# A change to a kernel

A Trainium2 kernel in raw Bass. Each change is traced through the code before it is run; then its result is given, and at the end why.

## The inputs

From the reference program:

~~~python
kernel_name = 'mk_adj_ffn_d1_adj_r2_4d13cf'
~~~

The reference program's inputs, by name, type and shape:

~~~text
x: float32 [16, 512, 128]
adj: float32 [512, 512]
L0_gnn_alpha_train: float32 [512]
L0_gnn_w: float32 [128, 128]
L0_gnn_d: float32 [128]
L0_gnn_fc_in_w: float32 [128, 128]
L0_gnn_fc_in_b: float32 [128]
L0_ffn_router_w: float32 [8, 128]
L0_ffn_w1: float32 [8, 341, 128]
L0_ffn_w2: float32 [8, 128, 341]
L0_ffn_w3: float32 [8, 341, 128]
~~~

## The kernel

This version passes the check below. Parts that the changes do not touch are left out, as marked.

~~~python
from contextlib import ExitStack
from math import comb
import numpy as np
import concourse.bass as bass
from concourse import mybir
F32 = mybir.dt.float32
F16 = mybir.dt.float16
U32 = mybir.dt.uint32
I32 = mybir.dt.int32
ALU = mybir.AluOpType
ACT = mybir.ActivationFunctionType
AX = mybir.AxisListType.X
P = 128
D = 128
N = 512
NC = N // P
NB = 16
TOKENS = NB * N
STEPS = 8
DT = 1.0 / STEPS
EPS = 1e-5
GB = 4
NG = NB // GB
GT = GB * NC
E = 8
HID = 341
HC = 3
SLOT = 256
CAP = TOKENS + SLOT
DUMMY = E * CAP
ROWS = DUMMY + SLOT
NTILES = (2 * TOKENS + E * (SLOT - 1)) // SLOT
NTAB = 80
UNROLL = 8
FIRST = 16
ROW = D + 2
SA = [0, 10, 14, 12]
SV = [0, 6, 10]
SZ = 6
SW = 6
SU = 6
def p2(n):
    return float(2.0 ** n)
C_ID, C_IOM, C_EB, C_TOK, C_SCAN, C_BIN, C_TILE, C_ONE, C_END = np.cumsum(
# ... lines 45 to 50 left out
    tt = np.arange(GT)
# ... lines 52 to 60 left out
    pad = np.zeros((SLOT, ROW), np.uint32)
    pad[:, D] = TOKENS + np.arange(SLOT)
    return c, h, pad
def wait_apart(eng, sem, value, tiny):
    eng.wait_ge(sem, value)
    tiny()
# ... lines 67 to 69 left out
    def done(self, ins):
        self.n += 1
        return ins.then_inc(self.sem, 1)
    def wait(self):
        self.eng.wait_ge(self.sem, self.base + self.n)
    def wait_apart(self, tiny):
        wait_apart(self.eng, self.sem, self.base + self.n, tiny)
    def end(self):
        assert self.n == self.per, (self.n, self.per)
def gnn_moe_kernel(nc, x, adj, adj_t, alpha, w_t, d, fc_w, fc_b, router_t, w1_t, w3_t, w2_t, c32, c16, pad, out):
    with ExitStack() as ctx:
        def sb(name, shape, dt):
            return ctx.enter_context(nc.sbuf_tensor(name, shape, dt))
        def sem(name):
            return ctx.enter_context(nc.semaphore(name))
        slots = nc.dram_tensor("slots", (ROWS, ROW), U32, kind="Internal").ap()
        k32 = sb("k32", [P, C_END], F32)
        k16 = sb("k16", [P, 3 * P], F16)
        ident16, tri16, ones16 = k16[:, 0:P], k16[:, P:2 * P], k16[:, 2 * P:3 * P]
        ident32 = k32[:, C_ID:C_ID + P]
        X = sb("X", [P, (NB + 1) * NC, D], F32)
# ... lines 91 to 93 left out
        B = sb("B", [P, 3, 2, NC, N], F16)
# ... lines 95 to 104 left out
        XT = sb("XT", [P, 2, 2, N], F16)
        V = sb("V", [P, 2, 2, 2, N], F16)
# ... lines 107 to 110 left out
        U = sb("U", [P, 2, NC, GB * D], F16)
# ... lines 112 to 117 left out
        var2 = sb("var2", [P, 2, NC], F32)
        rstd2 = sb("rstd2", [P, 2, NC], F32)
        xn2 = sb("xn2", [P, 2, NC, D], F32)
        spare = sb("spare", [P, 3], F32)
        mhalf = sb("mhalf", [P, NC], F32)
        pay = sb("pay", [P, 2, GT, ROW], U32)
        payh = pay[:].bitcast(F16)
        payf = pay[:].bitcast(F32)
        XR = sb("XR", [P, 2, 2, NC, P], F16)
# ... lines 127 to 135 left out
        ex = sb("ex", [P, GT, E], F32)
        ssum = sb("ssum", [P, GT], F32)
        key = sb("key", [P, GT, E], F32)
        first = sb("first", [P, GT], F32)
        oh = sb("oh", [P, 2, GT, E], F32)
        rest = sb("rest", [P, GT, E], F32)
        m2 = sb("m2", [P, GT], F32)
        den = sb("den", [P, GT], F32)
        gate = sb("gate", [P, 2, GT], F32)
        M16 = sb("M16", [P, E, GT], F16)
        incl = sb("incl", [P, E, GT], F32)
        pos = sb("pos", [P, E, GT], F32)
# ... lines 148 to 151 left out
        tok = sb("tok", [P, GT], F32)
# ... lines 153 to 165 left out
        tabi = stage[:, 3 * NTAB * E + 6 * NTAB:3 * NTAB * E + 12 * NTAB].bitcast(I32).rearrange("p (a t) -> p a t", a=6)
# ... lines 167 to 174 left out
        XS = carve(UNROLL * 2 * 2 * ROW, U32, "p (r a w) -> p r a w", r=UNROLL, a=2)
        XSh, XSf = XS.bitcast(F16), XS.bitcast(F32)
# ... lines 177 to 180 left out
        Y = xn[:, :, 0:2, :]
        assert at[0] <= 3 * 2 * NC * N
        ps = ctx.enter_context(nc.psum_tensor("ps", [P, 8, 512], F32))
        psT = ps[:, 0, :].bitcast(F16).rearrange("p (h n) -> p h n", h=2)
        psR = ps[:, 7, :]
        S = {}
        def s(name):
            if name not in S:
                S[name] = sem(name)
            return S[name]
        x_rows = x.rearrange("b (k p) d -> p (b k) d", p=P)
        out_rows = out[0:TOKENS, :].rearrange("(t p) d -> p t d", p=P)
        def y_free(t, u):
            return FIRST + (32 * (t // 2) if isinstance(t, int) else 16 * t - 16 * (u % 2))
# ... lines 195 to 214 left out
        def _(sp):
# ... lines 216 to 242 left out
            sp.wait_ge(s("out_st"), 16 * NG)
            sp.wait_ge(s("table"), 1)
            for e in range(E):
                r = sp.value_load(padrow[0:1, e:e + 1], min_val=0, max_val=DUMMY - SLOT)
                sp.dma_start(slots[bass.ds(r, SLOT), :], pad).then_inc(s("pad_st"), 16)
            sp.wait_ge(s("pad_st"), 16 * E)
            sp.wait_ge(s("added1"), FIRST)
            sp.wait_ge(s("scatter"), FIRST + 16 * 2 * GT * NG)
            for t in range(UNROLL):
                r = sp.value_load(tabi[0:1, 0, t:t + 1], min_val=0, max_val=DUMMY)
                sp.dma_start(XS[:, t], slots[bass.ds(r, SLOT), :].rearrange("(p a) w -> p a w", a=2)).then_inc(s(f"xs{t}"), 16)
            with sp.Fori(1, NTILES // UNROLL) as i:
                for u in range(UNROLL):
                    sp.wait_ge(s(f"added{u % 2}"), FIRST + 16 * UNROLL * i - 16 * UNROLL + 32 * (u // 2 + 1))
                    r = sp.value_load(tabi[0:1, 0, bass.ds(i * UNROLL + u, 1)], min_val=0, max_val=DUMMY)
                    sp.dma_start(XS[:, u], slots[bass.ds(r, SLOT), :].rearrange("(p a) w -> p a w", a=2)).then_inc(s(f"xs{u}"), 16)
# ... lines 259 to 266 left out
        def _(pool):
# ... lines 268 to 272 left out
            nc.gpsimd.memset(W3[:, :, :, HID:], 0.0)
            nc.gpsimd.memset(W2[:, :, :, HC - 1, :], 0.0).then_inc(s("zero_w"), 1)
            nc.gpsimd.memset(uall[:, :, 0:1], p2(SU)).then_inc(s("u0"), 1)
            pool.wait_ge(s("zero_out"), 1)
            nc.gpsimd.dma_start(out[TOKENS:TOKENS + SLOT, :].rearrange("(a p) d -> p a d", p=P),
                                Uf[:, 0, 0:2 * D].rearrange("p (a d) -> p a d", a=2)).then_inc(s("added0"), 16)
            nc.gpsimd.dma_start(slots[DUMMY:DUMMY + P, :], pad[0:P, :]).then_inc(s("added1"), 16)
            nc.gpsimd.dma_start(slots[DUMMY + P:DUMMY + SLOT, :], pad[P:SLOT, :]).then_inc(s("scatter"), 16)
            pool.wait_ge(s("mhalf"), 1)
            def ln1_rstd(b, q):
                pool.wait_ge(s("var"), b + 1)
                nc.gpsimd.tensor_tensor(rstd[:, q], var[:, q], mhalf[:], ALU.pow).then_inc(s("rstd"), 1)
            def ln1_lo(b, q):
                pool.wait_ge(s("xn_hi"), b + 1)
                nc.gpsimd.tensor_tensor(Xh[:, q, 1], xn[:, q], Xh[:, q, 0], ALU.subtract).then_inc(s("xn_split"), 1)
            def scatters(g):
                wait_apart(pool, s("route"), g + 2, tiny)
                for k in range(2):
                    for tt in range(GT):
                        nc.gpsimd.indirect_dma_start(
                            out=slots, out_offset=bass.IndirectOffsetOnAxis(ap=idx[:, k, tt:tt + 1], axis=0),
                            in_=pay[:, k, tt, :], in_offset=None).then_inc(s("scatter"), 16)
            def ln2_rstd(g):
                for q in range(NC):
                    pool.wait_ge(s("var2"), NC * g + q + 1)
                    nc.gpsimd.tensor_tensor(rstd2[:, q % 2], var2[:, q % 2], mhalf[:], ALU.pow).then_inc(s("rstd2"), 1)
            def bias_add(b):
                pool.wait_ge(s("xn_ready"), b + 1)
                nc.gpsimd.tensor_tensor(X[:, bass.ds(b * NC, NC), :], X[:, bass.ds(b * NC, NC), :], biasf[:],
                                        ALU.add).then_inc(s("x_bias"), 1)
            ln1_rstd(0, 0)
            ln1_lo(0, 0)
            pool.wait_ge(s("bias"), 1)
            def body(g, tail):
                for j in range(GB):
                    b = g * GB + j
                    bias_add(b)
                    ln1_rstd(b + 1, (j + 1) % 2)
                    ln1_lo(b + 1, (j + 1) % 2)
                    if tail and j == 1:
                        ln2_rstd(g - 1)
                if tail:
                    scatters(g - 1)
            body(0, False)
            with pool.Fori(1, NG) as g:
                body(g, True)
            ln2_rstd(NG - 1)
            scatters(NG - 1)
            pool.wait_ge(s("table"), 1)
            pool.wait_ge(s("out_st"), 16 * NG)
            def add_tile(t, u, col):
                w0 = pool.value_load(tabi[0:1, 2, col], min_val=FIRST, max_val=32 * NTAB)
                w1 = pool.value_load(tabi[0:1, 3, col], min_val=FIRST, max_val=32 * NTAB)
                pool.wait_ge(s("added0"), w0)
                pool.wait_ge(s("added1"), w1)
                pool.wait_ge(s("tick"), NG + t)
# ... lines 329 to 339 left out
        def _(act):
# ... lines 341 to 345 left out
            def ln1_hi(b, q):
                act.wait_ge(s("xn_ready"), b + 1)
                copy(Xh[:, q, 0], xn[:, q]).then_inc(s("xn_hi"), 1)
# ... lines 349 to 353 left out
            for j in (1, 2):
                for i in range(NC):
                    act.wait_ge(s("pow_done"), (j - 1) * NC + i + 1)
                    copy(B[:, j, 0, i], ps[:, 4 + i, :], p2(SA[j + 1] - SA[1] - SA[j])).then_inc(s("pow_hi"), 1)
            def xt_evac(b, q):
                act.wait_ge(s("xt_done"), b + 1)
                copy(XT[:, q], psT).then_inc(s("xt_ready"), 1)
            def v_hi(b, q):
                for r in range(2):
                    act.wait_ge(s("v_done"), 2 * b + r + 1)
                    copy(V[:, q, 0, r], ps[:, 1 + r, :], p2(SV[r + 1] - SA[r + 1])).then_inc(s("v_hi"), 1)
            def z_hi(b, j, cs):
                for c in cs:
                    act.wait_ge(s("z_done"), NC * b + c + 1)
                    z = ps[:, 3 + c % 2, 0:3 * D]
                    copy(Z2[:, 0, c, j, :], z[:, 0:D], p2(-SZ))
                    copy(Z1[:, c, j, :], z[:, D:2 * D], p2(-SZ)).then_inc(s("z_hi"), 1)
            def u_hi(g):
                for i in range(NC):
                    act.wait_ge(s("u_full"), NC * g + i + 1)
                    copy(U[:, 0, i], Uf[:, i % 2]).then_inc(s("u_hi"), 1)
            def ln2_hi(g):
                for q in range(NC):
                    act.wait_ge(s("xn2_ready"), NC * g + q + 1)
                    copy(payh[:, 0, q * GB:(q + 1) * GB, 0:D], xn2[:, q % 2]).then_inc(s("xn2_hi"), 1)
                    act.wait_ge(s("xn2_lo"), NC * g + q + 1)
                    copy(payh[:, 1, q * GB:(q + 1) * GB, 0:2 * D],
                         payh[:, 0, q * GB:(q + 1) * GB, 0:2 * D]).then_inc(s("pay_x"), 1)
            def rt_evac(g, q):
                act.wait_ge(s("rt_done"), NC * g + q + 1)
                copy(XR[:, q % 2].rearrange("p h t n -> p (h t n)"), ps[:, 5 + q % 2, :].bitcast(F16)).then_inc(s("rt_ready"), 1)
            def expo(g):
                act.wait_ge(s("dl_ready"), g + 1)
                nc.scalar.activation(ex[:], dl[:], ACT.Exp, scale=p2(-SW)).then_inc(s("ex_ready"), 1)
            def weights(k):
                if k < 2:
                    act.wait_ge(s("in_f"), 16 * (k + 1))
                    src = stage[:, 0:E * HID].rearrange("p (e h) -> p e h", e=E)
                    copy((W1, W3)[k][:, 0, :, 0:HID], src, p2(SW)).then_inc(s("f_hi"), 1)
                else:
                    act.wait_ge(s("in_f"), 16 * (2 + HC))
                    act.wait_ge(s("zero_w"), 1)
                    for c in range(HC):
                        n = min(P, HID - c * P)
                        src = stage[0:n, c * E * D:(c + 1) * E * D].rearrange("p (e d) -> p e d", e=E)
                        ins = copy(W2[0:n, 0, :, c, :], src, p2(SW))
                    ins.then_inc(s("f_hi"), 1)
            def body(g, tail):
                for j in range(GB):
                    b = g * GB + j
                    if tail and j == 2:
                        ln2_hi(g - 1)
                    xt_evac(b, j % 2)
                    v_hi(b, j % 2)
                    if tail and j == 2:
                        rt_evac(g - 1, 0)
                        rt_evac(g - 1, 1)
                    if tail and j == 0:
                        u_hi(g - 1)
                    if j:
                        z_hi(b - 1, j - 1, (0, 1))
                    ln1_hi(b + 1, (j + 1) % 2)
                    if j:
                        z_hi(b - 1, j - 1, (2, 3))
                    if tail and j == 2:
                        rt_evac(g - 1, 2)
                        rt_evac(g - 1, 3)
                    if tail and j == 3:
                        expo(g - 1)
                    if not tail and j < 3:
                        weights(j)
                z_hi(g * GB + 3, 3, range(NC))
            body(0, False)
            with act.Fori(1, NG) as g:
                body(g, True)
            u_hi(NG - 1)
            ln2_hi(NG - 1)
            for q in range(NC):
                rt_evac(NG - 1, q)
            expo(NG - 1)
            def xt(t, q):
                act.wait_ge(s("fx_done"), t + 1)
                copy(XTf[:, q], ps[:, 6, 0:SLOT].bitcast(F16).rearrange("p (h s) -> p h s", h=2)).then_inc(s("fx_ready"), 1)
            def silu(t, q):
                for c in range(HC):
                    act.wait_ge(s("h_done"), HC * t + c + 1)
                    nc.scalar.activation(sil[:, q, c], ps[:, HC * q + c, 0:SLOT], ACT.Silu,
                                         scale=p2(-SW)).then_inc(s("sil"), 1)
            def y_out(t, u):
                act.wait_ge(s("y_done"), t + 1)
                if not (isinstance(t, int) and t < 2):
                    act.wait_ge(s(f"added{u % 2}"), y_free(t, u))
                for a in range(2):
                    ins = nc.scalar.activation(Y[:, u % 2, a], ps[:, 7, a * D:(a + 1) * D], ACT.Identity,
                                               scale=XSf[:, u, a, D + 1:D + 2])
                ins.then_inc(s("y_ready"), 1)
            tiles_loop(act, lambda t, u: xt(t, u % 2), lambda t, u: silu(t, u % 2), y_out)
        @block.vector
        def _(dve):
            v = nc.vector
# ... lines 454 to 470 left out
            def ln1_stats(b, q):
                ln_stats(lambda c: X[:, b * NC + c, :] if isinstance(b, int) else X[:, bass.ds(b * NC + c, 1), :].rearrange("p a d -> p (a d)"),
                         q, "ln1_st", b, stats, mv, var, "var")
            def ln1_norm(b, q):
                dve.wait_ge(s("rstd"), b + 1)
                for c in range(NC):
                    row = X[:, b * NC + c, :] if isinstance(b, int) else X[:, bass.ds(b * NC + c, 1), :].rearrange("p a d -> p (a d)")
                    ins = v.tensor_scalar(xn[:, q, c], row, mv[:, q, c, 0:1], rstd[:, q, c:c + 1], ALU.subtract, ALU.mult)
                ins.then_inc(s("xn_ready"), 1)
# ... lines 480 to 571 left out
            v.tensor_copy(run[:], k32[:, C_EB:C_EB + E]).then_inc(s("route"), 1)
            w.done(v.tensor_copy(tok[:], k32[:, C_TOK:C_TOK + GT]))
            w.wait()
            dve.wait_ge(s("zero_x"), 1)
            dve.wait_ge(s("zero_out"), 1)
            dve.wait_ge(s("added0"), FIRST)
            def v_lo(b, q):
                for r in range(2):
                    dve.wait_ge(s("v_hi"), 2 * b + r + 1)
                    v.scalar_tensor_tensor(V[:, q, 1, r], ps[:, 1 + r, :], p2(SV[r + 1] - SA[r + 1]), V[:, q, 0, r],
                                           ALU.mult, ALU.subtract).then_inc(s("v_split"), 1)
            def z_lo(b, j, cs):
                for c in cs:
                    if c == 0:
                        dve.wait_ge(s("x_bias"), b + 1)
                    dve.wait_ge(s("z_hi"), NC * b + c + 1)
                    z = ps[:, 3 + c % 2, 0:3 * D]
                    if isinstance(b, int):
                        row = X[:, b * NC + c, :]
                    else:
                        row = X[:, bass.ds(b * NC + c, 1), :].rearrange("p a d -> p (a d)")
                    v.scalar_tensor_tensor(row, z[:, 2 * D:3 * D], p2(-SZ), row, ALU.mult, ALU.add)
                    v.scalar_tensor_tensor(Z2[:, 1, c, j, :], z[:, 0:D], p2(-SZ), Z2[:, 0, c, j, :],
                                           ALU.mult, ALU.subtract).then_inc(s("z_split"), 1)
            def u_all(g):
                def lo(i):
                    dve.wait_ge(s("u_hi"), NC * g + i + 1)
                    v.tensor_tensor(U[:, 1, i], Uf[:, i % 2], U[:, 0, i], ALU.subtract).then_inc(s("u_lo"), 1)
                for i in range(NC):
                    dve.wait_ge(s("s2_done"), 2 * NC * g + i + 1)
                    if i >= 2:
                        dve.wait_ge(s("u_lo"), NC * g + i - 1)
                    v.scalar_tensor_tensor(Uf[:, i % 2], ps[:, 5 + i % 2, :], p2(-SA[3]), Z1[:, i].rearrange("p b d -> p (b d)"),
                                           ALU.mult, ALU.add).then_inc(s("u_full"), 1)
                    if i:
                        lo(i - 1)
                lo(NC - 1)
            def x2_chunk(g, q):
                st = Steps(dve, s("x2_steps"), g * NC + q, 1)
                dve.wait_ge(s("s2_done"), 2 * NC * g + NC + q + 1)
                rows = X[:, bass.ds(g * GT, GT), :].rearrange("p (b k) d -> p b k d", k=NC)[:, :, q, :]
                st.done(v.scalar_tensor_tensor(rows, ps[:, 5 + q % 2, :].rearrange("p (b d) -> p b d", b=GB), p2(-SA[3]), rows,
                                               ALU.mult, ALU.add))
                st.wait()
                row = lambda c: rows[:, c, :]
                ln_stats(row, q % 2, "ln2_st", g * NC + q, stats2, mv2, var2, "var2")
            def ln2_norm(g, q):
                rows = X[:, bass.ds(g * GT, GT), :].rearrange("p (b k) d -> p b k d", k=NC)[:, :, q, :]
                dve.wait_ge(s("rstd2"), NC * g + q + 1)
                for c in range(GB):
                    ins = v.tensor_scalar(xn2[:, q % 2, c], rows[:, c, :], mv2[:, q % 2, c, 0:1], rstd2[:, q % 2, c:c + 1],
                                          ALU.subtract, ALU.mult)
                ins.then_inc(s("xn2_ready"), 1)
            def ln2_lo(g, q):
                dve.wait_ge(s("xn2_hi"), NC * g + q + 1)
                v.tensor_tensor(payh[:, 0, q * GB:(q + 1) * GB, D:2 * D], xn2[:, q % 2], payh[:, 0, q * GB:(q + 1) * GB, 0:D],
                                ALU.subtract).then_inc(s("xn2_lo"), 1)
            def x2_all(g):
                for q in range(NC):
                    x2_chunk(g, q)
                    if q:
                        ln2_norm(g, q - 1)
                        ln2_lo(g, q - 1)
                ln2_norm(g, NC - 1)
                ln2_lo(g, NC - 1)
            def top2(g):
                st = Steps(dve, s("top2"), g, 15)
                dve.wait_ge(s("logits"), g + 1)
                lg = psR[:, 0:P].rearrange("p (t e) -> p t e", e=E)
                iom = k32[:, C_IOM:C_IOM + E].unsqueeze(1).to_broadcast([P, GT, E])
                wide = lambda a: a.unsqueeze(2).to_broadcast([P, GT, E])
                st.done(v.tensor_reduce(mx[:], lg, AX, ALU.max))
                st.wait()
                v.tensor_tensor(dl[:], lg, wide(mx[:]), ALU.subtract).then_inc(s("dl_ready"), 1)
                dve.wait_ge(s("dl_ready"), g + 1)
                st.done(v.scalar_tensor_tensor(key[:], dl[:], 0.0, iom, ALU.is_equal, ALU.mult))
                st.wait()
                st.done(v.tensor_reduce(first[:], key[:], AX, ALU.min))
                st.wait()
                st.done(v.tensor_tensor(oh[:, 0], key[:], wide(first[:]), ALU.is_equal))
                dve.wait_ge(s("ex_ready"), g + 1)
                v.tensor_reduce(ssum[:], ex[:], AX, ALU.add)
                st.wait()
                st.done(v.scalar_tensor_tensor(rest[:], oh[:, 0], -2.0, ex[:], ALU.mult, ALU.add))
                st.wait()
                st.done(v.tensor_reduce(m2[:], rest[:], AX, ALU.max))
                st.wait()
                st.done(v.tensor_tensor(key[:], rest[:], wide(m2[:]), ALU.is_equal))
                v.tensor_scalar(den[:], m2[:], 1.0, None, ALU.add)
                st.wait()
                st.done(v.tensor_tensor(key[:], key[:], iom, ALU.mult))
                st.wait()
                st.done(v.tensor_reduce(first[:], key[:], AX, ALU.min))
                st.wait()
                st.done(v.tensor_tensor(oh[:, 1], key[:], wide(first[:]), ALU.is_equal))
                st.wait()
                v.tensor_tensor(M16[:].rearrange("p e t -> p t e"), oh[:, 0], oh[:, 1], ALU.add).then_inc(s("mask"), 1)
                st.done(v.scalar_tensor_tensor(den[:], ssum[:], 1e-9, den[:], ALU.mult, ALU.add))
                st.wait()
                st.done(v.tensor_scalar(den[:], den[:], p2(SW), None, ALU.mult))
                st.wait()
                st.done(v.reciprocal(gate[:, 0], den[:]))
                st.wait()
                st.done(v.tensor_tensor(gate[:, 1], gate[:, 0], m2[:], ALU.mult))
                st.wait()
                v.tensor_copy(payf[:, :, :, D + 1], gate[:])
                for k in range(2):
                    v.tensor_copy(pay[:, k, :, D], tok[:])
                st.done(v.tensor_scalar(tok[:], tok[:], float(GT * P), None, ALU.add))
                st.end()
            def place(g):
                st = Steps(dve, s("place"), g, 6)
# ... lines 684 to 700 left out
                st.done(v.tensor_reduce(slotf[:].rearrange("p k t -> p (k t)"), prod[:].rearrange("p k t e -> p (k t) e"),
                                        AX, ALU.add))
                st.wait()
                v.tensor_copy(idx[:], slotf[:]).then_inc(s("route"), 1)
                st.end()
            def weights(k):
                dve.wait_ge(s("f_hi"), k + 1)
# ... lines 708 to 719 left out
            def body(g, tail):
                for j in range(GB):
                    b = g * GB + j
                    v_lo(b, j % 2)
                    if tail and j == 0:
                        u_all(g - 1)
                    if j == GB - 1:
                        if isinstance(g, int):
                            dve.wait_ge(s("in_x"), 16 * min(g + 2, NG))
                        else:
                            dve.wait_ge(s("in_x"), 16 * NG)
                    ln1_stats(b + 1, (j + 1) % 2)
                    if j:
                        z_lo(b - 1, j - 1, (0, 1))
                    ln1_norm(b + 1, (j + 1) % 2)
                    if j:
                        z_lo(b - 1, j - 1, (2, 3))
                    if tail and j == 1:
                        if tail == "loop":
                            dve.wait_ge(s("scatter"), 16 * 2 * GT * (g - 1) + FIRST)
                        x2_all(g - 1)
                    if tail and j == 3:
                        top2(g - 1)
                    if not tail and j < 3:
                        weights(j)
                if tail:
                    place(g - 1)
                z_lo(g * GB + 3, 3, (0, 1, 2, 3))
            body(0, None)
            with dve.Fori(1, NG) as g:
                body(g, "loop")
            u_all(NG - 1)
            dve.wait_ge(s("scatter"), 16 * 2 * GT * (NG - 1) + FIRST)
            x2_all(NG - 1)
            top2(NG - 1)
            place(NG - 1)
            st = Steps(dve, s("tab_steps"), 0, 14)
            first_row = k32[:, C_EB:C_EB + E]
            dve.wait_ge(s("route"), NG + 1)
            st.done(v.tensor_tensor(cnt[:, 0], run[:], first_row, ALU.subtract))
            v.tensor_copy(padrow[:], run[:])
# ... lines 761 to 795 left out
            v.tensor_scalar(tabi[:, 3], tabi[:, 4], FIRST, None, ALU.add).then_inc(s("table"), 1)
# ... lines 797 to 813 left out
        def _(pe):
# ... lines 815 to 870 left out
            def xt(b, q):
                pe.wait_ge(s("xn_split"), b + 1)
                if not (isinstance(b, int) and b < 1):
                    pe.wait_ge(s("xt_ready"), b)
                for h in range(2):
                    for c in range(NC):
                        ins = nc.tensor.transpose(psT[:, h, c * P:(c + 1) * P], Xh[:, q, h, c, :], ident16)
                ins.then_inc(s("xt_done"), 1)
            def vv(b, q):
                if not (isinstance(b, int) and b < 1):
                    pe.wait_ge(s("v_split"), 2 * b)
                for r in range(2):
                    for k in range(NC):
                        ins = passes(ps[:, 1 + r, :], lambda h: Xh[:, q, h, k, :], lambda h: B[:, r, h, k], k == 0, k == NC - 1)
                    ins.then_inc(s("v_done"), 1)
            def zz(b, q):
                pe.wait_ge(s("xt_ready"), b + 1)
                pe.wait_ge(s("v_split"), 2 * b + 2)
                for c in range(NC):
                    if not (isinstance(b, int) and b < 1 and c < 2):
                        pe.wait_ge(s("z_split"), NC * b + c - 1)
                    n = slice(c * P, (c + 1) * P)
                    for r in range(3):
                        ins = passes(ps[:, 3 + c % 2, 0:3 * D], lambda h: XT[:, q, h, n] if r == 0 else V[:, q, h, r - 1, n],
                                     lambda h: G16[:, h, r].rearrange("p i d -> p (i d)"), r == 0, r == 2)
                    ins.then_inc(s("z_done"), 1)
# ... lines 897 to 915 left out
            def rt(g, q):
                pe.wait_ge(s("xn2_lo"), NC * g + q + 1)
                if q < 2:
                    pe.wait_ge(s("x2_steps"), NC * g + q + 3)
                else:
                    pe.wait_ge(s("rt_ready"), NC * g + q - 1)
                bank = ps[:, 5 + q % 2, :].bitcast(F16)
                for h in range(2):
                    for t in range(GB):
                        ins = nc.tensor.transpose(bank[:, (h * GB + t) * P:(h * GB + t + 1) * P],
                                                  payh[:, 0, q * GB + t, h * D:(h + 1) * D], ident16)
                ins.then_inc(s("rt_done"), 1)
            def logits(g, q):
                pe.wait_ge(s("rt_ready"), NC * g + q + 1)
                if q == 0:
                    pe.wait_ge(s("route"), g + 1)
                for t in range(GB):
                    tt = q * GB + t
                    ins = passes(psR[:, tt * E:(tt + 1) * E], lambda h: XR[:, q % 2, h, t], lambda h: wr16[:, h], True, True)
                if q == NC - 1:
                    ins.then_inc(s("logits"), 1)
            def prefix(g):
                pe.wait_ge(s("mask"), g + 1)
                m = M16[:].rearrange("p e t -> p (e t)")
                mm(psR[:, P:2 * P], tri16, m, start=True, stop=True)
                mm(psR[:, 2 * P:3 * P], ones16, m, start=True, stop=True).then_inc(s("prefix"), 1)
            def body(g, tail):
                for j in range(GB):
                    b = g * GB + j
                    xt(b, j % 2)
                    vv(b, j % 2)
                    if tail and j == 0:
                        s2(g - 1, False)
                    if tail and j == 2:
                        rt(g - 1, 0)
                        rt(g - 1, 1)
                    if tail and j == 3:
                        logits(g - 1, 2)
                        logits(g - 1, 3)
                    if j:
                        zz(b - 1, (j - 1) % 2)
                    if tail and j == 1:
                        s2(g - 1, True)
                    if tail and j == 2:
                        logits(g - 1, 0)
                        logits(g - 1, 1)
                        rt(g - 1, 2)
                        rt(g - 1, 3)
                if tail:
                    prefix(g - 1)
                zz(g * GB + 3, 1)
            body(0, False)
            pe.wait_ge(s("router"), 1)
            with pe.Fori(1, NG) as g:
# ... lines 970 to 1025 left out
def kernel(x, adj, L0_gnn_alpha_train, L0_gnn_w, L0_gnn_d, L0_gnn_fc_in_w, L0_gnn_fc_in_b, L0_ffn_router_w,
# ... lines 1027 to 1030 left out
    c32, c16, pad = shape_constants()
# ... lines 1032 to 1050 left out
    args = [nc.dram_tensor(n, a.shape, mybir.dt.from_np(a.dtype), kind="ExternalInput").ap() for n, a in arrays.items()]
    out = nc.dram_tensor("out_rows", (TOKENS + SLOT, D), F32, kind="ExternalOutput").ap()
# ... lines 1053 to 1056 left out
~~~

## The check

Each version is built for the chip and then run in the instruction-level simulator with its race detector on. The run must end, and the outputs must be finite and agree with the reference within bounds. A version can fail by a data race, a semaphore race, a deadlock, NaN or inf, wrong values, a read of memory that it has not written, or a refusal by the build. The simulator fills memory that was never written with NaN and refuses most reads of bytes that still belong to an earlier tile.

## Change 1, to the kernel above

~~~diff
--- before.py
+++ after.py
@@ -33,7 +33,7 @@
 NTAB = 80
 UNROLL = 8
 FIRST = 16
-ROW = D + 2
+ROW = D + 1 + E
 SA = [0, 10, 14, 12]
 SV = [0, 6, 10]
 SZ = 6
@@ -120,7 +120,7 @@
         xn2 = sb("xn2", [P, 2, NC, D], F32)
         spare = sb("spare", [P, 3], F32)
         mhalf = sb("mhalf", [P, NC], F32)
-        pay = sb("pay", [P, 2, GT, ROW], U32)
+        pay = sb("pay", [P, GT, ROW], U32)
         payh = pay[:].bitcast(F16)
         payf = pay[:].bitcast(F32)
         XR = sb("XR", [P, 2, 2, NC, P], F16)
@@ -141,7 +141,7 @@
         rest = sb("rest", [P, GT, E], F32)
         m2 = sb("m2", [P, GT], F32)
         den = sb("den", [P, GT], F32)
-        gate = sb("gate", [P, 2, GT], F32)
+        rden = sb("rden", [P, GT], F32)
         M16 = sb("M16", [P, E, GT], F16)
         incl = sb("incl", [P, E, GT], F32)
         pos = sb("pos", [P, E, GT], F32)
@@ -285,17 +285,17 @@
             def ln1_lo(b, q):
                 pool.wait_ge(s("xn_hi"), b + 1)
                 nc.gpsimd.tensor_tensor(Xh[:, q, 1], xn[:, q], Xh[:, q, 0], ALU.subtract).then_inc(s("xn_split"), 1)
-            def scatters(g):
+            def route(g):
                 wait_apart(pool, s("route"), g + 2, tiny)
-                for k in range(2):
-                    for tt in range(GT):
+            def scatters(tiles):
+                for tt in tiles:
+                    for k in range(2):
                         nc.gpsimd.indirect_dma_start(
                             out=slots, out_offset=bass.IndirectOffsetOnAxis(ap=idx[:, k, tt:tt + 1], axis=0),
-                            in_=pay[:, k, tt, :], in_offset=None).then_inc(s("scatter"), 16)
-            def ln2_rstd(g):
-                for q in range(NC):
-                    pool.wait_ge(s("var2"), NC * g + q + 1)
-                    nc.gpsimd.tensor_tensor(rstd2[:, q % 2], var2[:, q % 2], mhalf[:], ALU.pow).then_inc(s("rstd2"), 1)
+                            in_=pay[:, tt, :], in_offset=None).then_inc(s("scatter"), 16)
+            def ln2_rstd(g, q):
+                pool.wait_ge(s("var2"), NC * g + q + 1)
+                nc.gpsimd.tensor_tensor(rstd2[:, q % 2], var2[:, q % 2], mhalf[:], ALU.pow).then_inc(s("rstd2"), 1)
             def bias_add(b):
                 pool.wait_ge(s("xn_ready"), b + 1)
                 nc.gpsimd.tensor_tensor(X[:, bass.ds(b * NC, NC), :], X[:, bass.ds(b * NC, NC), :], biasf[:],
@@ -303,21 +303,35 @@
             ln1_rstd(0, 0)
             ln1_lo(0, 0)
             pool.wait_ge(s("bias"), 1)
-            def body(g, tail):
+            def body(g, tail, moves):
+                if moves:
+                    route(g - 2)
                 for j in range(GB):
                     b = g * GB + j
                     bias_add(b)
                     ln1_rstd(b + 1, (j + 1) % 2)
+                    if moves and j < 2:
+                        scatters(range(8 * j, 8 * j + 2))
                     ln1_lo(b + 1, (j + 1) % 2)
+                    if moves and j == 0:
+                        scatters(range(2, 8))
+                    if moves and j == 1:
+                        scatters(range(10, 12))
                     if tail and j == 1:
-                        ln2_rstd(g - 1)
-                if tail:
-                    scatters(g - 1)
-            body(0, False)
-            with pool.Fori(1, NG) as g:
-                body(g, True)
-            ln2_rstd(NG - 1)
-            scatters(NG - 1)
+                        for q in range(NC):
+                            ln2_rstd(g - 1, q)
+                            if moves and q < 2:
+                                scatters(range(12 + 2 * q, 14 + 2 * q))
+            body(0, False, False)
+            body(1, True, False)
+            with pool.Fori(2, NG) as g:
+                body(g, True, True)
+            route(NG - 2)
+            scatters(range(GT))
+            for q in range(NC):
+                ln2_rstd(NG - 1, q)
+            route(NG - 1)
+            scatters(range(GT))
             pool.wait_ge(s("table"), 1)
             pool.wait_ge(s("out_st"), 16 * NG)
             def add_tile(t, u, col):
@@ -358,10 +372,9 @@
             def xt_evac(b, q):
                 act.wait_ge(s("xt_done"), b + 1)
                 copy(XT[:, q], psT).then_inc(s("xt_ready"), 1)
-            def v_hi(b, q):
-                for r in range(2):
-                    act.wait_ge(s("v_done"), 2 * b + r + 1)
-                    copy(V[:, q, 0, r], ps[:, 1 + r, :], p2(SV[r + 1] - SA[r + 1])).then_inc(s("v_hi"), 1)
+            def v_hi(b, q, r):
+                act.wait_ge(s("v_done"), 2 * b + r + 1)
+                copy(V[:, q, 0, r], ps[:, 1 + r, :], p2(SV[r + 1] - SA[r + 1])).then_inc(s("v_hi"), 1)
             def z_hi(b, j, cs):
                 for c in cs:
                     act.wait_ge(s("z_done"), NC * b + c + 1)
@@ -372,13 +385,11 @@
                 for i in range(NC):
                     act.wait_ge(s("u_full"), NC * g + i + 1)
                     copy(U[:, 0, i], Uf[:, i % 2]).then_inc(s("u_hi"), 1)
-            def ln2_hi(g):
-                for q in range(NC):
-                    act.wait_ge(s("xn2_ready"), NC * g + q + 1)
-                    copy(payh[:, 0, q * GB:(q + 1) * GB, 0:D], xn2[:, q % 2]).then_inc(s("xn2_hi"), 1)
-                    act.wait_ge(s("xn2_lo"), NC * g + q + 1)
-                    copy(payh[:, 1, q * GB:(q + 1) * GB, 0:2 * D],
-                         payh[:, 0, q * GB:(q + 1) * GB, 0:2 * D]).then_inc(s("pay_x"), 1)
+            def ln2_hi(g, q, moved):
+                act.wait_ge(s("xn2_ready"), NC * g + q + 1)
+                if moved:
+                    act.wait_ge(s("scatter"), FIRST + 16 * 2 * GT * (g - 1) + 16 * 2 * GB * (q + 1))
+                copy(payh[:, q * GB:(q + 1) * GB, 0:D], xn2[:, q % 2]).then_inc(s("xn2_hi"), 1)
             def rt_evac(g, q):
                 act.wait_ge(s("rt_done"), NC * g + q + 1)
                 copy(XR[:, q % 2].rearrange("p h t n -> p (h t n)"), ps[:, 5 + q % 2, :].bitcast(F16)).then_inc(s("rt_ready"), 1)
@@ -398,40 +409,51 @@
                         src = stage[0:n, c * E * D:(c + 1) * E * D].rearrange("p (e d) -> p e d", e=E)
                         ins = copy(W2[0:n, 0, :, c, :], src, p2(SW))
                     ins.then_inc(s("f_hi"), 1)
-            def body(g, tail):
+            def body(g, tail, moved):
                 for j in range(GB):
                     b = g * GB + j
+                    xt_evac(b, j % 2)
+                    if tail and j == 3:
+                        rt_evac(g - 1, 2)
+                        rt_evac(g - 1, 3)
+                    v_hi(b, j % 2, 0)
                     if tail and j == 2:
-                        ln2_hi(g - 1)
-                    xt_evac(b, j % 2)
-                    v_hi(b, j % 2)
-                    if tail and j == 2:
-                        rt_evac(g - 1, 0)
-                        rt_evac(g - 1, 1)
+                        ln2_hi(g - 1, 3, moved)
+                    v_hi(b, j % 2, 1)
+                    if j < 3:
+                        ln1_hi(b + 1, (j + 1) % 2)
                     if tail and j == 0:
                         u_hi(g - 1)
                     if j:
                         z_hi(b - 1, j - 1, (0, 1))
-                    ln1_hi(b + 1, (j + 1) % 2)
+                    if tail and j == 3:
+                        expo(g - 1)
+                    if j == 3:
+                        ln1_hi(b + 1, (j + 1) % 2)
                     if j:
                         z_hi(b - 1, j - 1, (2, 3))
+                    if tail and j == 1:
+                        for q in range(3):
+                            ln2_hi(g - 1, q, moved)
                     if tail and j == 2:
-                        rt_evac(g - 1, 2)
-                        rt_evac(g - 1, 3)
-                    if tail and j == 3:
-                        expo(g - 1)
+                        rt_evac(g - 1, 0)
+                        rt_evac(g - 1, 1)
                     if not tail and j < 3:
                         weights(j)
                 z_hi(g * GB + 3, 3, range(NC))
-            body(0, False)
-            with act.Fori(1, NG) as g:
-                body(g, True)
+            body(0, False, False)
+            body(1, True, False)
+            with act.Fori(2, NG) as g:
+                body(g, True, True)
             u_hi(NG - 1)
-            ln2_hi(NG - 1)
+            for q in range(NC):
+                ln2_hi(NG - 1, q, True)
             for q in range(NC):
                 rt_evac(NG - 1, q)
             expo(NG - 1)
-            def xt(t, q):
+            def xt(t, u):
+                q = u % 2
+                act.reg_load(expert[u], tabi[0:1, 1, t:t + 1] if isinstance(t, int) else tabi[0:1, 1, bass.ds(t, 1)])
                 act.wait_ge(s("fx_done"), t + 1)
                 copy(XTf[:, q], ps[:, 6, 0:SLOT].bitcast(F16).rearrange("p (h s) -> p h s", h=2)).then_inc(s("fx_ready"), 1)
             def silu(t, q):
@@ -439,15 +461,18 @@
                     act.wait_ge(s("h_done"), HC * t + c + 1)
                     nc.scalar.activation(sil[:, q, c], ps[:, HC * q + c, 0:SLOT], ACT.Silu,
                                          scale=p2(-SW)).then_inc(s("sil"), 1)
+            expert = [act.alloc_register(f"act_expert{u}") for u in range(UNROLL)]
             def y_out(t, u):
+                e = act.snap(expert[u], min_val=0, max_val=E - 1)
                 act.wait_ge(s("y_done"), t + 1)
                 if not (isinstance(t, int) and t < 2):
                     act.wait_ge(s(f"added{u % 2}"), y_free(t, u))
                 for a in range(2):
                     ins = nc.scalar.activation(Y[:, u % 2, a], ps[:, 7, a * D:(a + 1) * D], ACT.Identity,
-                                               scale=XSf[:, u, a, D + 1:D + 2])
+                                               scale=XSf[:, u, a, bass.ds(e + (D + 1), 1)])
                 ins.then_inc(s("y_ready"), 1)
-            tiles_loop(act, lambda t, u: xt(t, u % 2), lambda t, u: silu(t, u % 2), y_out)
+            act.wait_ge(s("table"), 1)
+            tiles_loop(act, xt, lambda t, u: silu(t, u % 2), y_out)
         @block.vector
         def _(dve):
             v = nc.vector
@@ -575,11 +600,10 @@
             dve.wait_ge(s("zero_x"), 1)
             dve.wait_ge(s("zero_out"), 1)
             dve.wait_ge(s("added0"), FIRST)
-            def v_lo(b, q):
-                for r in range(2):
-                    dve.wait_ge(s("v_hi"), 2 * b + r + 1)
-                    v.scalar_tensor_tensor(V[:, q, 1, r], ps[:, 1 + r, :], p2(SV[r + 1] - SA[r + 1]), V[:, q, 0, r],
-                                           ALU.mult, ALU.subtract).then_inc(s("v_split"), 1)
+            def v_lo(b, q, r):
+                dve.wait_ge(s("v_hi"), 2 * b + r + 1)
+                v.scalar_tensor_tensor(V[:, q, 1, r], ps[:, 1 + r, :], p2(SV[r + 1] - SA[r + 1]), V[:, q, 0, r],
+                                       ALU.mult, ALU.subtract).then_inc(s("v_split"), 1)
             def z_lo(b, j, cs):
                 for c in cs:
                     if c == 0:
@@ -624,22 +648,14 @@
                 ins.then_inc(s("xn2_ready"), 1)
             def ln2_lo(g, q):
                 dve.wait_ge(s("xn2_hi"), NC * g + q + 1)
-                v.tensor_tensor(payh[:, 0, q * GB:(q + 1) * GB, D:2 * D], xn2[:, q % 2], payh[:, 0, q * GB:(q + 1) * GB, 0:D],
+                v.tensor_tensor(payh[:, q * GB:(q + 1) * GB, D:2 * D], xn2[:, q % 2], payh[:, q * GB:(q + 1) * GB, 0:D],
                                 ALU.subtract).then_inc(s("xn2_lo"), 1)
-            def x2_all(g):
-                for q in range(NC):
-                    x2_chunk(g, q)
-                    if q:
-                        ln2_norm(g, q - 1)
-                        ln2_lo(g, q - 1)
-                ln2_norm(g, NC - 1)
-                ln2_lo(g, NC - 1)
-            def top2(g):
-                st = Steps(dve, s("top2"), g, 15)
+            lg = psR[:, 0:P].rearrange("p (t e) -> p t e", e=E)
+            iom = k32[:, C_IOM:C_IOM + E].unsqueeze(1).to_broadcast([P, GT, E])
+            wide = lambda a: a.unsqueeze(2).to_broadcast([P, GT, E])
+            def first_choice(g):
+                st = Steps(dve, s("first"), g, 4)
                 dve.wait_ge(s("logits"), g + 1)
-                lg = psR[:, 0:P].rearrange("p (t e) -> p t e", e=E)
-                iom = k32[:, C_IOM:C_IOM + E].unsqueeze(1).to_broadcast([P, GT, E])
-                wide = lambda a: a.unsqueeze(2).to_broadcast([P, GT, E])
                 st.done(v.tensor_reduce(mx[:], lg, AX, ALU.max))
                 st.wait()
                 v.tensor_tensor(dl[:], lg, wide(mx[:]), ALU.subtract).then_inc(s("dl_ready"), 1)
@@ -649,15 +665,17 @@
                 st.done(v.tensor_reduce(first[:], key[:], AX, ALU.min))
                 st.wait()
                 st.done(v.tensor_tensor(oh[:, 0], key[:], wide(first[:]), ALU.is_equal))
+                st.end()
+            def second_choice(g):
+                st = Steps(dve, s("second"), g, 6)
                 dve.wait_ge(s("ex_ready"), g + 1)
+                dve.wait_ge(s("first"), 4 * (g + 1))
+                st.done(v.scalar_tensor_tensor(rest[:], oh[:, 0], -2.0, ex[:], ALU.mult, ALU.add))
+                st.wait()
+                st.done(v.tensor_reduce(m2[:], rest[:], AX, ALU.max))
                 v.tensor_reduce(ssum[:], ex[:], AX, ALU.add)
                 st.wait()
-                st.done(v.scalar_tensor_tensor(rest[:], oh[:, 0], -2.0, ex[:], ALU.mult, ALU.add))
-                st.wait()
-                st.done(v.tensor_reduce(m2[:], rest[:], AX, ALU.max))
-                st.wait()
                 st.done(v.tensor_tensor(key[:], rest[:], wide(m2[:]), ALU.is_equal))
-                v.tensor_scalar(den[:], m2[:], 1.0, None, ALU.add)
                 st.wait()
                 st.done(v.tensor_tensor(key[:], key[:], iom, ALU.mult))
                 st.wait()
@@ -666,18 +684,20 @@
                 st.done(v.tensor_tensor(oh[:, 1], key[:], wide(first[:]), ALU.is_equal))
                 st.wait()
                 v.tensor_tensor(M16[:].rearrange("p e t -> p t e"), oh[:, 0], oh[:, 1], ALU.add).then_inc(s("mask"), 1)
-                st.done(v.scalar_tensor_tensor(den[:], ssum[:], 1e-9, den[:], ALU.mult, ALU.add))
-                st.wait()
-                st.done(v.tensor_scalar(den[:], den[:], p2(SW), None, ALU.mult))
-                st.wait()
-                st.done(v.reciprocal(gate[:, 0], den[:]))
-                st.wait()
-                st.done(v.tensor_tensor(gate[:, 1], gate[:, 0], m2[:], ALU.mult))
-                st.wait()
-                v.tensor_copy(payf[:, :, :, D + 1], gate[:])
-                for k in range(2):
-                    v.tensor_copy(pay[:, k, :, D], tok[:])
+                st.end()
+            def gates(g):
+                st = Steps(dve, s("gates"), g, 5)
+                dve.wait_ge(s("mask"), g + 1)
+                st.done(v.scalar_tensor_tensor(den[:], ssum[:], 1e-9, m2[:], ALU.mult, ALU.add))
+                v.tensor_tensor(rest[:], M16[:].rearrange("p e t -> p t e"), ex[:], ALU.mult)
+                st.wait()
+                st.done(v.tensor_scalar(den[:], den[:], 1.0, p2(SW), ALU.add, ALU.mult))
+                v.tensor_copy(pay[:, :, D], tok[:])
+                st.wait()
+                st.done(v.reciprocal(rden[:], den[:]))
                 st.done(v.tensor_scalar(tok[:], tok[:], float(GT * P), None, ALU.add))
+                st.wait()
+                st.done(v.tensor_tensor(payf[:, :, D + 1:], rest[:], wide(rden[:]), ALU.mult))
                 st.end()
             def place(g):
                 st = Steps(dve, s("place"), g, 6)
@@ -701,6 +721,7 @@
                 st.done(v.tensor_reduce(slotf[:].rearrange("p k t -> p (k t)"), prod[:].rearrange("p k t e -> p (k t) e"),
                                         AX, ALU.add))
                 st.wait()
+                dve.wait_ge(s("gates"), 5 * (g + 1))
                 v.tensor_copy(idx[:], slotf[:]).then_inc(s("route"), 1)
                 st.end()
             def weights(k):
@@ -720,38 +741,66 @@
             def body(g, tail):
                 for j in range(GB):
                     b = g * GB + j
-                    v_lo(b, j % 2)
+                    q, n = j % 2, (j + 1) % 2
+                    v_lo(b, q, 0)
+                    if j == GB - 1:
+                        dve.wait_ge(s("in_x"), 16 * (min(g + 2, NG) if isinstance(g, int) else NG))
+                    ln1_stats(b + 1, n)
+                    if tail and j == 2:
+                        ln2_norm(g - 1, 3)
+                        ln2_lo(g - 1, 2)
+                    v_lo(b, q, 1)
+                    if tail and j == 2:
+                        ln2_lo(g - 1, 3)
+                    if j < 3:
+                        ln1_norm(b + 1, n)
                     if tail and j == 0:
                         u_all(g - 1)
-                    if j == GB - 1:
-                        if isinstance(g, int):
-                            dve.wait_ge(s("in_x"), 16 * min(g + 2, NG))
-                        else:
-                            dve.wait_ge(s("in_x"), 16 * NG)
-                    ln1_stats(b + 1, (j + 1) % 2)
                     if j:
-                        z_lo(b - 1, j - 1, (0, 1))
-                    ln1_norm(b + 1, (j + 1) % 2)
+                        z_lo(b - 1, j - 1, (0,))
+                    if tail and j == 3:
+                        first_choice(g - 1)
                     if j:
-                        z_lo(b - 1, j - 1, (2, 3))
+                        z_lo(b - 1, j - 1, (1,))
+                    if j == 3:
+                        ln1_norm(b + 1, n)
+                    if j:
+                        z_lo(b - 1, j - 1, (2,))
+                        z_lo(b - 1, j - 1, (3,))
+                    if tail and j == 3:
+                        second_choice(g - 1)
                     if tail and j == 1:
-                        if tail == "loop":
-                            dve.wait_ge(s("scatter"), 16 * 2 * GT * (g - 1) + FIRST)
-                        x2_all(g - 1)
-                    if tail and j == 3:
-                        top2(g - 1)
+                        x2_chunk(g - 1, 0)
+                        x2_chunk(g - 1, 1)
+                        ln2_norm(g - 1, 0)
+                        x2_chunk(g - 1, 2)
+                        ln2_norm(g - 1, 1)
+                        ln2_lo(g - 1, 0)
+                        x2_chunk(g - 1, 3)
+                        ln2_norm(g - 1, 2)
+                        ln2_lo(g - 1, 1)
                     if not tail and j < 3:
                         weights(j)
+                z_lo(g * GB + 3, 3, (0,))
+                if tail:
+                    gates(g - 1)
+                z_lo(g * GB + 3, 3, (1, 2, 3))
                 if tail:
                     place(g - 1)
-                z_lo(g * GB + 3, 3, (0, 1, 2, 3))
-            body(0, None)
+            body(0, False)
             with dve.Fori(1, NG) as g:
-                body(g, "loop")
+                body(g, True)
             u_all(NG - 1)
-            dve.wait_ge(s("scatter"), 16 * 2 * GT * (NG - 1) + FIRST)
-            x2_all(NG - 1)
-            top2(NG - 1)
+            for q in range(NC):
+                x2_chunk(NG - 1, q)
+                if q:
+                    ln2_norm(NG - 1, q - 1)
+                    ln2_lo(NG - 1, q - 1)
+            ln2_norm(NG - 1, NC - 1)
+            ln2_lo(NG - 1, NC - 1)
+            first_choice(NG - 1)
+            second_choice(NG - 1)
+            gates(NG - 1)
             place(NG - 1)
             st = Steps(dve, s("tab_steps"), 0, 14)
             first_row = k32[:, C_EB:C_EB + E]
@@ -883,10 +932,10 @@
                     for k in range(NC):
                         ins = passes(ps[:, 1 + r, :], lambda h: Xh[:, q, h, k, :], lambda h: B[:, r, h, k], k == 0, k == NC - 1)
                     ins.then_inc(s("v_done"), 1)
-            def zz(b, q):
+            def zz(b, q, cs=range(NC)):
                 pe.wait_ge(s("xt_ready"), b + 1)
                 pe.wait_ge(s("v_split"), 2 * b + 2)
-                for c in range(NC):
+                for c in cs:
                     if not (isinstance(b, int) and b < 1 and c < 2):
                         pe.wait_ge(s("z_split"), NC * b + c - 1)
                     n = slice(c * P, (c + 1) * P)
@@ -923,7 +972,7 @@
                 for h in range(2):
                     for t in range(GB):
                         ins = nc.tensor.transpose(bank[:, (h * GB + t) * P:(h * GB + t + 1) * P],
-                                                  payh[:, 0, q * GB + t, h * D:(h + 1) * D], ident16)
+                                                  payh[:, q * GB + t, h * D:(h + 1) * D], ident16)
                 ins.then_inc(s("rt_done"), 1)
             def logits(g, q):
                 pe.wait_ge(s("rt_ready"), NC * g + q + 1)
@@ -943,12 +992,14 @@
                 for j in range(GB):
                     b = g * GB + j
                     xt(b, j % 2)
+                    if tail and j == 3:
+                        logits(g - 1, 0)
+                        logits(g - 1, 1)
+                        rt(g - 1, 2)
+                        rt(g - 1, 3)
                     vv(b, j % 2)
                     if tail and j == 0:
                         s2(g - 1, False)
-                    if tail and j == 2:
-                        rt(g - 1, 0)
-                        rt(g - 1, 1)
                     if tail and j == 3:
                         logits(g - 1, 2)
                         logits(g - 1, 3)
@@ -957,13 +1008,12 @@
                     if tail and j == 1:
                         s2(g - 1, True)
                     if tail and j == 2:
-                        logits(g - 1, 0)
-                        logits(g - 1, 1)
-                        rt(g - 1, 2)
-                        rt(g - 1, 3)
+                        rt(g - 1, 0)
+                        rt(g - 1, 1)
+                zz(g * GB + 3, 1, (0, 1, 2))
                 if tail:
                     prefix(g - 1)
-                zz(g * GB + 3, 1)
+                zz(g * GB + 3, 1, (3,))
             body(0, False)
             pe.wait_ge(s("router"), 1)
             with pe.Fori(1, NG) as g:
~~~

### Trace

1. Hunks in order.
 - `ROW` goes from 130 to 137 words. This affects `slots`, `pad`, `pay` and `XS`.
 - `pay` loses its k axis, and `gate` becomes `rden`.
 - Pool: `scatters` takes tile lists, `route` is split out, and scattering of group g-2 moves into body g.
 - ACT: `v_hi` is split. `ln2_hi` is per q, with a new wait on `scatter`, and the `pay_x` copy is gone. Expert registers choose the `scale` column.
 - DVE: `v_lo` is split. `x2_all` and `top2` become `x2_chunk` calls, `first_choice`, `second_choice` and `gates`. The `scatter` waits are removed, and `place` waits on `gates`.
 - PE: `zz` takes a chunk list; `rt`, `logits` and `prefix` move.

2. Shapes. `pay` shrinks from 2·16·130·4 = 16640 bytes to 16·137·4 = 8768 bytes per partition. `XS` grows from 4160 to 4384 half-words inside the carve. The other carves are left out, so their total cannot be formed. `payh[:, ..., 0:D]` and `D:2 * D` fill words 0 to 127, word 128 is the token, and words 129 to 136 are eight gates. `payf[:, :, D + 1:]` is [P,16,8], matching `rest` and `wide(rden[:])`.

3. Gate values. Before, they were 1/den and m2/den. Now `rest = M16 * ex`. The first choice has ex = exp(0) = 1, and the second has ex = m2, because `rest` there was ex − 2·oh0. den is (ssum·1e-9 + m2 + 1)·2^6 in both. Both copies of a row carry both gates, and `bass.ds(e + (D + 1), 1)` takes the tile's expert. The values agree.

4. Step counts. `first_choice` has mx, key, first, oh = 4. `second_choice` has rest, m2, key, key, first, oh = 6. `gates` has den, den, rden, tok, payf = 5. The waits `4 * (g + 1)` and `5 * (g + 1)` match. `ssum` and the masked `rest` are not counted, but counted DVE instructions that follow them in the FIFO are awaited before their readers.

5. Does the LN2 reordering overwrite a buffer early? Chunk 2 rewrites `var2[0]` and `mv2[0]` after `ln2_norm(0)`, which waited on `rstd2`. `ln2_norm(2)` rewrites `xn2[0]` after `ln2_lo(0)`, which waited on `xn2_hi`. Norm 3 at j = 2 follows lo 1. Pool rewrites `rstd2[0]` for q = 2 only after chunk 2, hence after norm 0. These close.

6. Does the new order deadlock? At j = 2, ACT does v_hi 0, then ln2_hi 3, then v_hi 1. DVE does v_lo 0, norm 3, lo 2, v_lo 1, lo 3, so each is fed. At j = 3, PE does logits 0,1, rt 2,3, vv, logits 2,3. ACT evacuates rt 2,3 before v_hi, as PE does rt 2,3 before `vv`, and `first_choice` gets its logits. `expo` follows z_hi(0,1), and DVE's z_lo(0) precedes `first_choice`. `prefix` needs `mask`, which comes before DVE's last z_lo. `zz` chunk 2 needs only z_lo 0, which DVE runs before `gates`. No cycle appears in the printed lines. Whether a left-out line waits on the removed `pay_x` cannot be seen.

7. PSUM. rt 0 and 1 use banks 5 and 6 after `x2_steps` has passed chunks 2 and 3. rt 2 and 3 wait for `rt_ready`. XR[0] is rewritten after rt 2, which PE completes after logits 0 and 1. Bank 7 is rewritten by `prefix` after `mask`, later than DVE's reads of `lg`. These close.

8. Expert registers. `act.wait_ge(s("table"), 1)` precedes `tiles_loop`, so `tabi` row 1 is complete before `reg_load`. Eight registers match UNROLL. `tiles_loop` is left out, so the u it passes cannot be checked. A `scale` operand with a register offset is not settled by the Trainium skill either; nothing printed refutes it.

9. Who now protects `pay` and `idx` from rewriting while scatters read? The DVE wait is gone. ACT's `ln2_hi` has
 `act.wait_ge(s("scatter"), FIRST + 16 * 2 * GT * (g - 1) + 16 * 2 * GB * (q + 1))`.
 In body g = 2 it is called with group 1, so the thresholds are 16 + 0 + 128·(q+1): 144, 272, 400, 528. The q = 3 value, 528, is every increment issued so far: the initial pad DMA plus 32 scatters of group 0. The next scatters need `route` from `place(1)`, which comes after `xn2_hi` of q = 3. So that threshold is exact, and it orders DVE's `gates` and `idx` writes through `ln2_lo(3)`. Middle and last groups: group 2 in body 3 ends at 1040, and group 3 after the loop at 1552, likewise exact.

10. Is 144 at q = 0 exact? It is meant to say that the eight scatters of tiles 0 to 3 have read their rows. Pool issues tiles 0,1, then `ln1_lo`, then `scatters(range(2, 8))`, with no wait between tiles 3 and 4. Then come 8,9 and 10,11 at j = 1, and 12 to 15 between the `ln2_rstd` calls. No Pool line waits on ACT's `xn2_hi` or on `scatter` before tiles 4 to 11. So at least the sixteen scatters of tiles 4 to 11 can be in flight on the same semaphore while ACT waits for 144.

11. Can another set of increments make 144? Each DMA adds 16 as its engines finish, and no wait orders the increments of these scatters among themselves. The Trainium skill's DMA page says that when DMAs in flight share a semaphore, a wait for 16·(k+1) can pass before DMA k has landed, because a later DMA's completions fill the count. Engine completions drawn partly from tiles 4 to 7 can satisfy 144 while part of tile 3 is unread. The same holds for 272 and 400.

12. What follows the premature wait: `copy(payh[:, q * GB:(q + 1) * GB, 0:D], xn2[:, q % 2])` rewrites tiles 0 to 3. No other line orders it behind those reads: `xn2_ready` comes from DVE, which no longer waits on `scatter`. The previous code waited for 512·(g−1)+16, a total with no later scatter issued. Per-slot `xs{u}` and alternating `added0`/`added1` likewise keep other waits away from mixed increments. Here the separation is missing.

13. Tail: Pool runs `scatters(range(GT))` for group 2 in one run, and ACT waits 1168, 1296, 1424 with up to 32 DMAs outstanding. The ambiguity repeats.

14. Weighing: arithmetic, buffers and engine order close. The partial thresholds on `scatter` are an ambiguous wait met first in body 2 at q = 0; the overwrite of `pay` is its consequence. The reservation is that the detector may treat one Pool queue as ordered. The forecast is a semaphore race.

Verdict before the run: it fails with a semaphore race (chance of passing: 40 in 100).

### Result

The version failed with a semaphore race.

~~~text
SemaphoreRace: Activation (I-1976) waits for semaphore $113 scatter >= 144, which can be met by Pool (I-638) (incremented it to 16), Pool (I-728) (incremented it to 32), Pool (I-731) (incremented it to 48), Pool (I-734) (incremented it to 64), Pool (I-737) (incremented it to 80), Pool (I-742) (incremented it to 96), Pool (I-745) (incremented it to 112), Pool (I-748) (incremented it to 128), Pool (I-751) (incremented it to 144) and also by Pool (I-815) (incremented it to 400), Pool (I-826) (incremented it to 416), Pool (I-829) (incremented it to 432), Pool (I-832) (incremented it to 448), Pool (I-835) (incremented it to 464), Pool (I-842) (incremented it to 480), Pool (I-845) (incremented it to 496), Pool (I-848) (incremented it to 512), Pool (I-851) (incremented it to 528): on hardware the wait may pass after either.
~~~

## Trying a fix

Steps 10 and 11 found this. Activation's I-1976 is the q = 0 wait, `scatter` >= 144; Pool's listed increments to 400 through 528 can supply nine sixteens instead. The repair needs a total: 528 in body 2, which Pool reaches without `xn2_hi`.

~~~diff
--- before.py
+++ after.py
@@ -389,5 +389,5 @@
                 act.wait_ge(s("xn2_ready"), NC * g + q + 1)
                 if moved:
-                    act.wait_ge(s("scatter"), FIRST + 16 * 2 * GT * (g - 1) + 16 * 2 * GB * (q + 1))
+                    act.wait_ge(s("scatter"), FIRST + 16 * 2 * GT * g)
                 copy(payh[:, q * GB:(q + 1) * GB, 0:D], xn2[:, q % 2]).then_inc(s("xn2_hi"), 1)
             def rt_evac(g, q):
~~~

The waits become 528, 1040 and 1552, each the sum of all increments issued so far; the next scatters need `route`, which follows `xn2_hi`. The new risk is a deadlock at q = 0, but Pool's last scatters in the body need only `var2` of chunk 1, which DVE writes before `ln2_norm(g - 1, 0)`. The main risk left is a second fault in lines left out, such as `tiles_loop` with the expert registers. Chance of passing: 82 in 100.

The patched version passed the check.

The run confirms that whole-group waits close the race and bring no deadlock in the simulator; the patched version was not run on a chip. It cures the fault but adds more order than needed: `ln2_hi` for q = 0 to 2 now waits for tiles of later chunks too, giving up the change's per-chunk overlap. To keep that, `scatters` and its waiters could use a semaphore per chunk, so the try's "needs a total" on the shared semaphore is too strict as a general claim. "Need only `var2` of chunk 1" is false: `ln1_lo` also waits for `xn_hi`, which ACT increments before `ln2_hi`.

## Why change 1 failed

The rule is in the message and on the skill's DMA page: with DMAs in flight on one semaphore, a later one's completions can fill an earlier one's count.

On a chip the values could come out wrong (not run): nothing orders the 16 DMA engines, so ACT can overwrite `pay` rows still being read. The earlier kernel waited only for whole-group totals, on DVE before `x2_all` and on SP for the final one.

The trace in hindsight. The forecast was right. Steps 10 and 11 decided it, and they hold. Step 10's "at least the sixteen scatters of tiles 4 to 11" stands, and the message's 528 reaches further, to tile 15. The result settles step 14's doubt whether the detector takes one Pool queue as ordered: for the increments that this wait counts, it does not. Steps 2, 6 and 8 rested partly on left-out lines (`carve`, possible `pay_x` waits, `tiles_loop`). The patched version leaves the register-offset `scale` operand unchanged and passes the check.

To carry over. Where a wait counts only part of the DMAs on a semaphore, check whether later DMAs on the same semaphore can already be in flight although nothing has made their issuer wait for the counted ones; if so, the count does not say which ones have landed.
